# A change to a kernel

A Trainium2 kernel in raw Bass. Each change is traced through the code before it is run; then its result is given, and at the end why.

## The inputs

From the reference program:

~~~python
kernel_name = 'mk_lm_tower_d1_tok_ids1024_r4_21d450'
~~~

The reference program's inputs, by name, type and shape:

~~~text
x: int32 [32, 256]
L0_tok_codebook: float32 [2048, 256]
L0_tok_W1: float32 [256, 1024]
L0_tok_b1: float32 [1024]
L0_tok_W2: float32 [1024, 256]
L0_tok_b2: float32 [256]
L0_attn_q_w: float32 [1024, 256]
L0_attn_k_w: float32 [256, 256]
L0_attn_v_w: float32 [256, 256]
L0_attn_o_w: float32 [256, 1024]
L0_attn_dw_r: float32 [256, 1, 7]
L0_attn_pw_r: float32 [256, 256]
L0_attn_dw_i: float32 [256, 1, 7]
L0_attn_pw_i: float32 [256, 256]
L0_attn_gate_w: float32 [256, 256]
L0_attn_alpha_raw: float32 [1]
L0_ffn_gate_weight: float32 [64, 256]
L0_ffn_e_bias: float32 [64]
L0_ffn_w1: float32 [64, 128, 256]
L0_ffn_w2: float32 [64, 256, 128]
L0_ffn_w3: float32 [64, 128, 256]
L0_ffn_shared_gate: float32 [256, 256]
L0_ffn_shared_up: float32 [256, 256]
L0_ffn_shared_down: float32 [256, 256]
~~~

## The kernel

This version passes the check below. Parts that the changes do not touch are left out, as marked.

~~~python
from contextlib import ExitStack
import numpy as np
import concourse.bass as bass
from concourse import mybir
F32 = mybir.dt.float32
F16 = mybir.dt.float16
I32 = mybir.dt.int32
ALU = mybir.AluOpType
ACT = mybir.ActivationFunctionType
AX = mybir.AxisListType.X
P = 128
B, N, D = 32, 256, 256
T = B * N
TILES = T // P
DH = D // P
CODES, HID = 2048, 1024
HC = HID // P
CHUNK = 64
BINS = CHUNK // 2 + 1
LOW = 4
HIGH = BINS - LOW
TAPS = 7
PAD = TAPS - 1
# ... lines 24 to 27 left out
E, TOPK, NG, TG, FF, CAP = 64, 8, 8, 4, 128, 256
HALVES = CAP // P
XW = D + E
# ... lines 31 to 34 left out
CREDIT = 2
def finished(eng, sem, step):
    eng.wait_ge(sem, step + (1 + CREDIT))
def pool_finished(pool, k, sem, step):
    finished(pool, sem, step)
    pool.sem_inc(k.pool_waited, 1)
class Kept:
    pass
class Chain:
    def __init__(self, eng, sem):
        self.eng, self.sem, self.n = eng, sem, 0
    def mark(self, ins):
        ins.then_inc(self.sem, 1)
        self.n += 1
        return self.n
    def reach(self, n):
        self.eng.wait_ge(self.sem, n)
    def link(self, ins):
        self.reach(self.mark(ins))
    def restart(self):
        self.reach(self.n)
        self.eng.sem_clear(self.sem)
        self.n = 0
def shape_constants():
# ... lines 59 to 65 left out
    for c in range(2):
        rows = slice(c * CHUNK, (c + 1) * CHUNK)
# ... lines 68 to 74 left out
    rows = 4 * HIGH
# ... lines 76 to 93 left out
    before = (np.arange(NG)[None, :] < np.arange(NG)[:, None]).astype(float)
    tie = np.broadcast_to(np.stack([before, 1 - before]).reshape(1, 2 * NG * NG), (P, 2 * NG * NG))
    slot = np.broadcast_to(np.arange(CAP), (P, CAP))
    cols = np.zeros((P, 8))
# ... lines 98 to 104 left out
def build(nc, d, out, sizes):
    ctx = ExitStack()
    with ctx:
        def sb(name, shape, dt=F32):
            return ctx.enter_context(nc.sbuf_tensor(name, shape, dt))
# ... lines 110 to 112 left out
        k.dve_chain, k.act_chain, k.pool_chain = sem("dve_chain"), sem("act_chain"), sem("pool_chain")
        k.table = nc.dram_tensor("code_table", [CODES, 2 * D], F32)
        k.token_rows = nc.dram_tensor("token_rows", [T, XW], F32)
        k.z = sb("z", [P, TILES * D])
        k.const = sb("const", [P, sizes["c_f32"]])
        k.idft_high = sb("idft_high", [4 * HIGH, 2, 2, P])
        k.c16 = sb("c16", [P, sizes["c_f16"]], F16)
# ... lines 120 to 126 left out
        k.ident = part(P)
        k.tie = part(2 * NG * NG).rearrange("p (a g h) -> p a g h", a=2, g=NG)
        k.cols = part(8)
        k.slot_row, k.ident16, k.tile_col = k.c16[:, 0:CAP], k.c16[:, CAP:CAP + P], k.c16[:, CAP + P:CAP + P + 1]
        k.tri, k.ones = (k.c16[:, CAP + P + 2 + i * P:CAP + P + 2 + (i + 1) * P] for i in range(2))
        k.idx = sb("idx", [P, TILES], I32)
        k.alpha_raw = sb("alpha_raw", [P, 1])
        k.alpha = sb("alpha", [P, 1])
        k.low_T = sb("low_T", [P, DH, TILES * LOWC])
        k.att = sb("att", [P, GROUPS * D])
        k.counts = sb("counts", [P, 1 + E * TILES], F16)
        k.gather_idx = sb("gather_idx", [P, E, HALVES], I32)
        k.scatter_idx = sb("scatter_idx", [P, E, HALVES], I32)
        k.zeros = sb("zeros", [P, HALVES * D])[:, :]
        k.trash_zeroed, k.trash_stored, k.pool_waited = sem("trash_zeroed"), sem("trash_stored"), sem("pool_waited")
        stage_a(nc, d, k)
# ... lines 143 to 150 stand in the diff
    def __enter__(self):
        return self
    def __exit__(self, *a):
        return self.ctx.__exit__(*a)
    def sb(self, name, shape, dt=F32):
        return self.ctx.enter_context(self.nc.sbuf_tensor(f"{self.tag}_{name}", shape, dt))
    def bank(self, name, dt=F32):
        return self.ctx.enter_context(self.nc.psum_tensor(f"{self.tag}_ps_{name}", [P, 512], dt))
    def banks(self, name, n):
        return self.ctx.enter_context(self.nc.psum_tensor(f"{self.tag}_ps_{name}", [P, n, 512], F32))
    def sems(self, names):
        return [self.ctx.enter_context(self.nc.semaphore(f"{self.tag}_{n}")) for n in names.split()]
    def block(self):
        return self.ctx.enter_context(self.nc.Block())
def stage_a(nc, d, k):
    with Stage(nc, "a") as st:
        w_loaded, c_loaded = st.sems("w_loaded c_loaded")
        codes_loaded = st.sems("codes0 codes1 codes2 codes3")
        row_stored = st.sems("row_stored0 row_stored1")
        stages = st.sems("up_done gelu_done down_done row_read var_ready rstd_ready row_ready")
        up_done, gelu_done, down_done, row_read, var_ready, rstd_ready, row_ready = stages
        up = [st.bank(f"up{i}") for i in range(2)]
        down = [st.bank(f"down{i}") for i in range(2)]
# ... lines 174 to 182 left out
        rows = [zpart(2 * D) for _ in range(2)]
        stats = zpart(6)
        mv, veps, rstd = ([zpart(n) for _ in range(2)] for n in (2, 1, 1))
        block = st.block()
        @block.sync
        def _(sp):
            for s in stages:
                sp.sem_inc(s, CREDIT)
            sp.dma_start(w1, d["tok_W1"].rearrange("(c p) n -> p c n", p=P)).then_inc(w_loaded, 16)
            sp.dma_start(b1, d["tok_b1"]).then_inc(w_loaded, 16)
# ... lines 193 to 196 left out
            sp.dma_start(w2, d["tok_W2"].rearrange("(c p) n -> p c n", p=P)).then_inc(w_loaded, 16)
            sp.dma_start(b2, d["tok_b2"].partition_broadcast(P)).then_inc(w_loaded, 16)
# ... lines 199 to 204 left out
            with sp.Fori(0, 4) as g:
                for r in range(4):
                    finished(sp, row_ready, g * 4 + r)
                    sp.dma_start(k.table[bass.ds(g * 512 + r * P, P), :], rows[r % 2]).then_inc(row_stored[r % 2], 16)
# ... lines 209 to 211 left out
        def _(pe):
            pe.wait_ge(w_loaded, 16 * 4)
# ... lines 214 to 231 left out
        def _(act):
            act.wait_ge(w_loaded, 16 * 4)
            with act.Fori(0, 4) as g:
                for h in range(HC):
                    finished(act, up_done, g * HC + h)
                    if h == 0:
                        finished(act, down_done, g * 4 - 1)
                    nc.scalar.activation(hid[:, h, :], up[h % 2][:, :], ACT.Gelu_apprx_tanh,
                                         bias=b1[:, h:h + 1]).then_inc(gelu_done, 1)
            act.wait_ge(c_loaded, 16 * 5)
            nc.scalar.activation(k.alpha[:, 0:1], k.alpha_raw[:, :], ACT.Sigmoid)
        @block.gpsimd
        def _(pool):
            pool.wait_ge(c_loaded, 16 * 5)
            with pool.Fori(0, 8) as i:
                for par in range(2):
                    pool_finished(pool, k, var_ready, 2 * i + par)
                    nc.gpsimd.tensor_tensor(rstd[par], veps[par], k.cols[:, 4:5], ALU.pow).then_inc(rstd_ready, 1)
        @block.vector
        def _(dve):
            ch = Chain(dve, k.dve_chain)
            dve.wait_ge(w_loaded, 16 * 4)
            with dve.Fori(0, 4) as g:
                for r in range(4):
# ... lines 256 to 258 left out
                    nc.vector.tensor_tensor(row[:, D:2 * D], down[r % 2][:, 0:D], b2, ALU.add).then_inc(row_read, 1)
# ... lines 260 to 262 left out
                    nc.vector.tensor_scalar(veps[r % 2], mv[r % 2][:, 1:2], 1e-5, None, ALU.add).then_inc(var_ready, 1)
# ... lines 264 to 266 left out
                    nc.vector.tensor_tensor(row[:, D:2 * D], row[:, 0:D], row[:, D:2 * D], ALU.add).then_inc(row_ready, 1)
                ch.restart()
def stage_b(nc, d, k):
    with Stage(nc, "b") as st:
        w_loaded, pads_zeroed = st.sems("w_loaded pads_zeroed")
        rows_gathered = st.sems("rows_gathered0 rows_gathered1 rows_gathered2 rows_gathered3")
        idx_ready = st.sems("idx_ready")[0]
        stages = st.sems("dft_done gate_mm gate_turned mixed back_mm low_copied high_copied first_tap gate_ready gate_copied "
# ... lines 275 to 280 left out
        rows = [st.sb(f"rows{i}", [P, 2, 2 * D]) for i in range(4)]
# ... lines 282 to 287 left out
        gate = [st.sb(f"gate{i}", [P, 2 * D]) for i in range(4)]
        total = [st.sb(f"total{i}", [P, 2 * D]) for i in range(2)]
        spec_ps = st.banks("spec", 2)
        gate_ps, turn_ps = st.bank("gate"), st.bank("turn")
        mix_ps, back_ps = st.banks("mix", 2), st.banks("back", 2)
        block = st.block()
        BATCHES, PAIRS = B, B // 2
        @block.sync
        def _(sp):
            for s in stages:
                sp.sem_inc(s, CREDIT)
            sp.dma_start(pw[:, :, :, :], d["pw_T"].rearrange("r (c p) n -> p r c n", p=P)).then_inc(w_loaded, 16)
            sp.dma_start(gate_w[:, :, :], d["gate_wT"].rearrange("(c p) n -> p c n", p=P)).then_inc(w_loaded, 16)
            sp.dma_start(dw[:, :, :, :], d["dw"].rearrange("p (r c t) -> p r c t", r=2, c=DH)).then_inc(w_loaded, 16)
        @block.gpsimd
        def _(pool):
            def gather(s, slot):
                nc.gpsimd.tensor_copy(tile_idx[slot][:, :], k.idx[:, bass.ds(s * 2, 2)]).then_inc(idx_ready, 1)
                pool.wait_ge(idx_ready, s + 1)
                pool.sem_inc(k.pool_waited, 1)
                for t in range(2):
                    nc.gpsimd.indirect_dma_start(rows[slot][:, t, :], None, k.table[:, :],
                                                 bass.IndirectOffsetOnAxis(ap=tile_idx[slot][:, t:t + 1], axis=0),
                                                 bounds_check=CODES - 1).then_inc(rows_gathered[slot], 16)
# ... lines 312 to 322 left out
            def step(i, c, more=True):
                s = 4 * i + c
                slot = (c + 2) % 4
# ... lines 326 to 342 left out
        def _(pe):
            def spectrum(i, c):
                s, slot = 4 * i + c, c % 4
# ... lines 346 to 390 left out
            def body(i, j, last=PAIRS):
                pair, s = 2 * i + j, 4 * i + 2 * j
# ... lines 393 to 421 left out
        def _(act):
            def unpack(s, u, pair, pair_par):
# ... lines 424 to 427 left out
                for c in range(DH):
                    ins = nc.scalar.activation(high[pair_par][:, c, :, u, :, PAD:],
# ... lines 430 to 432 left out
            def tap0(s, pair, pair_par):
                finished(act, high_copied, s)
                finished(act, gelu_done, pair - 2)
                for c in range(DH):
                    for r in range(2):
                        last = nc.scalar.activation(conv[pair_par][:, c, r, :, :],
# ... lines 439 to 441 left out
            def gate_fn(s, u):
                finished(act, gate_mm, s)
                finished(act, gate_turned, s - 2)
                nc.scalar.activation(spread[u][:, :, :], gate_ps[:, 0:DH * 4].unsqueeze(2).to_broadcast([P, DH * 4, CHUNK]),
                                     ACT.Tanh, scale=0.5 / CHUNK).then_inc(gate_ready, 1)
# ... lines 447 to 463 left out
            def body(i, j, last=PAIRS):
                pair, s, nxt = 2 * i + j, 4 * i + 2 * j, (2 * j + 2) % 4
                if last > 2:
                    unpack(s + 4, 0, pair + 2, j % 2)
                mix_copy(s, 0)
                if last > 2:
                    unpack(s + 5, 1, pair + 2, j % 2)
                if last > 1:
                    gate_fn(s + 2, 0)
                mix_copy(s + 1, 1)
                if last > 2:
                    tap0(s + 5, pair + 2, j % 2)
                if last > 1:
                    gate_copy(s + 2, nxt)
                    gate_fn(s + 3, 1)
                    gate_copy(s + 3, nxt + 1)
                    gelu(pair + 1, (j + 1) % 2)
# ... lines 481 to 497 left out
        def _(dve):
            ch = Chain(dve, k.dve_chain)
            def convolve(pair, par):
                finished(dve, first_tap, pair)
                done = [0] * 4
# ... lines 503 to 521 left out
            def body(i, j, last=PAIRS):
                pair, s = 2 * i + j, 4 * i + 2 * j
                if last > 1:
                    convolve(pair + 1, (j + 1) % 2)
                for u in range(2):
                    sum_up(s + u, (2 * j + u) % 4)
# ... lines 528 to 541 left out
def stage_c(nc, d, k):
    with Stage(nc, "c") as st:
        w_loaded = st.sems("w_loaded")[0]
        stages = st.sems("rows_ready q_mm kv_mm q_copied kv_copied scores_mm biased max_ready exp_done normed turned "
                         "turned_act turned_dve values_mm values_act values_dve out_mm out_copied low_scaled")
# ... lines 547 to 552 left out
        rows = st.sb("rows", [P, DH, P])
# ... lines 554 to 565 left out
        block = st.block()
        INV = 1.0 / float(np.sqrt(HD))
        @block.sync
        def _(sp):
            for s in stages:
                sp.sem_inc(s, CREDIT)
            for w, name in ((q_w, "q_T"), (k_w, "k_T"), (v_w, "v_T"), (o_w, "o_T")):
                sp.dma_start(w[:, :, :], d[name].rearrange("(c p) n -> p c n", p=P)).then_inc(w_loaded, 16)
        @block.gpsimd
        def _(pool):
            with pool.Fori(0, GROUPS) as g:
                pool_finished(pool, k, kv_mm, g - 1)
                nc.gpsimd.tensor_copy(rows[:, :, :], k.low_T[:, :, bass.ds(g * P, P)]).then_inc(rows_ready, 1)
# ... lines 579 to 636 left out
        def _(act):
            with act.Fori(0, GROUPS) as g:
# ... lines 639 to 645 left out
                for n in range(4):
                    finished(act, max_ready, g * 4 + n)
                    for i in range(4):
                        ins = nc.scalar.activation(prob[:, n, i, :], prob[:, n, i, :], ACT.Exp, scale=INV,
# ... lines 650 to 661 left out
        def _(dve):
# ... lines 663 to 693 left out
def stage_d(nc, d, k, out):
    QT = 4
    STEPS = TILES // QT
    QE = QT * E
    with Stage(nc, "d") as st:
        w_loaded, counts_zeroed = st.sems("w_loaded counts_zeroed")
        rows_stored = st.sems("rows_stored0 rows_stored1")
        out_stored = st.sems("out_stored0 out_stored1")
        stages = st.sems("low_mm h_ready var_ready rstd_ready x_ready turned xT_ready route_mm scores_ready chosen counts_mm "
# ... lines 703 to 707 left out
        down = st.sb("down", [P, DH, D])
# ... lines 709 to 711 left out
        xT = [st.sb(f"xT{i}", [P, DH, QT * P]) for i in range(2)]
# ... lines 713 to 726 left out
        before = st.sb("before", [P, E], F16)
        wsum, winv = st.sb("wsum", [P, QT]), st.sb("winv", [P, QT])
        silu = [st.sb(f"silu{i}", [P, QT * P]) for i in range(2)]
        hidden = [st.sb(f"hidden{i}", [P, QT * P]) for i in range(2)]
        res = [st.sb(f"res{i}", [P, QT, D]) for i in range(2)]
        low_ps, x_ps = st.banks("low", 2), st.banks("x", 2)
        route_ps, count_ps = st.bank("route"), st.bank("count")
        gate_ps, up_ps = st.bank("gate"), st.bank("up")
        block = st.block()
        @block.sync
        def _(sp):
# ... lines 738 to 756 left out
        def _(pool):
            pool.wait_ge(k.trash_zeroed, 1)
            pool.dma_start(out[T:T + CAP, :].rearrange("(t p) n -> p t n", p=P),
                           k.zeros.rearrange("p (t n) -> p t n", t=HALVES)).then_inc(k.trash_stored, 16)
            with pool.Fori(0, STEPS) as s:
                pool_finished(pool, k, var_ready, s)
                nc.gpsimd.tensor_tensor(rstd[:, :], veps[:, :], k.cols[:, 4:5].to_broadcast([P, QT]), ALU.pow
                                        ).then_inc(rstd_ready, 1)
            pool.wait_ge(k.trash_stored, 16)
        @block.tensor
        def _(pe):
            def step(i, par):
# ... lines 769 to 787 left out
                for f in range(2):
# ... lines 789 to 793 left out
                    mm.then_inc(up_mm, 1)
# ... lines 795 to 799 left out
                mm.then_inc(down_mm, 1)
# ... lines 801 to 809 left out
                mm.then_inc(counts_mm, 1)
            pe.wait_ge(w_loaded, 16 * 4)
# ... lines 812 to 816 left out
        def _(act):
            with act.Fori(0, STEPS // 2) as i:
                for par in range(2):
                    s = 2 * i + par
                    finished(act, turned, s)
                    finished(act, down_mm, s - 2)
                    nc.scalar.activation(xT[par][:, :, :].rearrange("p c n -> p (c n)"),
                                         x_ps[:, :, :].rearrange("p c n -> p (c n)"), ACT.Copy).then_inc(xT_ready, 1)
                    finished(act, route_mm, s)
                    finished(act, chosen, s - 1)
                    finished(act, rows_ready, s - 1)
                    nc.scalar.activation(scores[:, :], route_ps[:, 0:QE], ACT.Sigmoid).then_inc(scores_ready, 1)
                    for f in range(2):
                        finished(act, up_mm, s * 2 + f)
                        finished(act, hidden_ready, s * 2 + (f - 2))
                        nc.scalar.activation(silu[f][:, :], gate_ps[:, :], ACT.Sigmoid).then_inc(silu_done, 1)
        @block.vector
        def _(dve):
# ... lines 835 to 837 left out
            def token_norm(s, par):
# ... lines 839 to 843 left out
                nc.vector.tensor_copy(veps[:, :], k.cols[:, 4:5].to_broadcast([P, QT])).then_inc(h_ready, 1)
# ... lines 845 to 852 left out
                nc.vector.tensor_scalar(veps[:, :], mv[:, :, 1], 1e-5, None, ALU.add).then_inc(var_ready, 1)
                finished(dve, rstd_ready, s)
                dve.wait_ge(rows_stored[par], (s - par) * 8)
                for t in range(QT):
                    ins = nc.vector.tensor_scalar(x[par][:, t, 0:D], h[par][:, t, :], mv[:, t, 0:1], rstd[:, t:t + 1],
                                                  ALU.subtract, ALU.mult)
                ins.then_inc(x_ready, 1)
            def choose(s, par):
# ... lines 861 to 874 left out
                for t in range(QT):
                    other = gs[:, t, :].unsqueeze(1).to_broadcast([P, NG, NG])
                    own = gs[:, t, :].unsqueeze(2).to_broadcast([P, NG, NG])
# ... lines 878 to 900 left out
            def weights(s, par):
# ... lines 902 to 907 left out
                nc.vector.scalar_tensor_tensor(out=w, in0=w, scalar=SCALE, in1=winv[:, :].unsqueeze(2).to_broadcast([P, QT, E]),
                                               op0=ALU.mult, op1=ALU.mult).then_inc(rows_ready, 1)
            def shared_expert(s, par):
                for f in range(2):
                    finished(dve, silu_done, s * 2 + f)
                    finished(dve, down_mm, s - 1)
                    ch.link(tt(silu[f][:, :], gate_ps[:, :], silu[f][:, :], ALU.mult))
                    tt(hidden[f][:, :], up_ps[:, :], silu[f][:, :], ALU.mult).then_inc(hidden_ready, 1)
            def count(s):
                finished(dve, counts_mm, s)
                to = k.counts[:, 1:].rearrange("p (e t) -> p t e", e=E)[:, bass.ds(s * QT, QT), :]
                nc.vector.tensor_scalar(to, count_ps[:, 0:QE].rearrange("p (t e) -> p t e", t=QT), COUNT_MAX, None, ALU.min
                                        ).then_inc(counted, 1)
                ch.link(nc.vector.tensor_reduce(sel_sum[:, :], sel[:, :].rearrange("p (t e) -> p e t", t=QT), AX, ALU.add))
                tt(before[:, :], before[:, :], sel_sum[:, :], ALU.add).then_inc(total_ready, 1)
            ch.link(nc.vector.memset(k.zeros, 0.0))
            nc.vector.memset(before[:, :], 0.0).then_inc(counts_zeroed, 1)
            nc.vector.memset(k.counts[:, 0:1], 0.0).then_inc(counts_zeroed, 1)
            nc.vector.memset(l3[:, :], 0.0).then_inc(k.trash_zeroed, 1)
            ch.restart()
            dve.wait_ge(w_loaded, 16 * 4)
            with dve.Fori(0, STEPS // 2) as i:
                for par in range(2):
                    s = 2 * i + par
                    token_norm(s, par)
                    shared_expert(s, par)
                    choose(s, par)
                    weights(s, par)
                    finished(dve, down_mm, s)
                    dve.wait_ge(out_stored[par], i * 16)
                    for b in range(2):
                        ins = tt(res[par][:, 2 * b:2 * b + 2, :].rearrange("p t n -> p (t n)"), x_ps[:, b, :],
                                 h[par][:, 2 * b:2 * b + 2, :].rearrange("p t n -> p (t n)"), ALU.add)
# ... lines 941 to 1192 stand in the diff
       ("q_T", [D, NH * HD], F32), ("k_T", [D, NKV * 2 * HD], F32), ("v_T", [D, NKV * HD], F32), ("o_T", [NH * HD, D], F32),
       ("route_T", [D, E], F32), ("e_bias", [1, E], F32), ("shared_T", [D, 2 * D], F32), ("down_T", [D, D], F32),
       ("experts", [E, P, 3 * D], F32)]
def kernel(x, L0_tok_codebook, L0_tok_W1, L0_tok_b1, L0_tok_W2, L0_tok_b2, L0_attn_q_w, L0_attn_k_w, L0_attn_v_w,
           L0_attn_o_w, L0_attn_dw_r, L0_attn_pw_r, L0_attn_dw_i, L0_attn_pw_i, L0_attn_gate_w, L0_attn_alpha_raw,
           L0_ffn_gate_weight, L0_ffn_e_bias, L0_ffn_w1, L0_ffn_w2, L0_ffn_w3, L0_ffn_shared_gate, L0_ffn_shared_up,
           L0_ffn_shared_down):
    import numpy as _np
    import concourse.bacc as _bacc
    from concourse.bass_utils import run_bass_kernel_spmd as _run
    def c(a):
        return _np.ascontiguousarray(a)
    def a_(a):
        return _np.asarray(a)
    f32, high, f16 = shape_constants()
    dw = _np.stack([a_(L0_attn_dw_r)[:, 0], a_(L0_attn_dw_i)[:, 0]]).reshape(2, DH, P, TAPS).transpose(2, 0, 1, 3)
    k_T = a_(L0_attn_k_w).reshape(NKV, 1, HD, D).repeat(2, 1).reshape(NKV * 2 * HD, D).T
    w1, w3 = (a_(w).transpose(0, 2, 1).reshape(E, DH, P, FF).transpose(0, 2, 1, 3).reshape(E, P, DH * FF)
              for w in (L0_ffn_w1, L0_ffn_w3))
    w2 = a_(L0_ffn_w2).transpose(0, 2, 1)
    arrays = {
        "x": c(a_(x).reshape(TILES, P).T), "codes_T": c(a_(L0_tok_codebook).T), "tok_W1": c(L0_tok_W1),
        "tok_b1": c(a_(L0_tok_b1).reshape(HC, P).T), "tok_W2": c(L0_tok_W2), "tok_b2": c(a_(L0_tok_b2).reshape(1, D)),
        "alpha_raw": c(a_(L0_attn_alpha_raw).reshape(1, 1)),
        "pw_T": c(_np.stack([a_(L0_attn_pw_r).T, a_(L0_attn_pw_i).T])), "gate_wT": c(a_(L0_attn_gate_w).T),
        "dw": c(dw.reshape(P, -1)), "q_T": c(a_(L0_attn_q_w).T), "k_T": c(k_T), "v_T": c(a_(L0_attn_v_w).T),
# ... lines 1219 to 1235 left out
~~~

## The check

Each version is built for the chip and then run in the instruction-level simulator with its race detector on. The run must end, and the outputs must be finite and agree with the reference within bounds. A version can fail by a data race, a semaphore race, a deadlock, NaN or inf, wrong values, a read of memory that it has not written, or a refusal by the build. The simulator fills memory that was never written with NaN and refuses most reads of bytes that still belong to an earlier tile. The race detector takes semaphore waits and drains, with what follows from them, as order. Queue order serves between TensorE's matmuls and transposes, except in the row-tile case below; on another engine it does not order a compute instruction's write after an earlier compute instruction's read, whatever the distance. It also counts as data races, when nothing orders them, two engines on one PSUM bank and 32-partition quadrant, reads included; two matmuls from different row tiles of one tiling mode into one bank and quadrant; and two Pool instructions in which different Q7 cores both read or both write the same 16 partitions, the cores being counted from each operand's start partition. A wait on an engine's compute instruction covers its earlier compute instructions. Most reads of SBUF or PSUM bytes last written under another tensor's name are refused, padding included.

## Change 1, to the kernel above

~~~diff
--- before.py
+++ after.py
@@ -143,8 +143,7 @@
         stage_b(nc, d, k)
         stage_c(nc, d, k)
         stage_d(nc, d, k, out)
-        stage_e(nc, d, k)
-        stage_f(nc, d, k, out)
+        stage_e(nc, d, k, out)
 class Stage:
     def __init__(self, nc, tag):
         self.nc, self.tag, self.ctx = nc, tag, ExitStack()
@@ -941,252 +940,277 @@
                     ins.then_inc(out_ready, 1)
                     count(s)
                 ch.restart()
-def stage_e(nc, d, k):
-    STEPS = E // 2
+def stage_e(nc, d, k, out):
+    PAIRS, LEAD, AHEAD, ROUND = E // 2, 4, 3, 4
+    LOOPS = (PAIRS - LEAD) // 2
     with Stage(nc, "e") as st:
-        stages = st.sems("counts_mm copied bounds_ready tile_found picked compared indices_ready col_ready")
-        counts_mm, copied, bounds_ready, tile_found, picked, compared, indices_ready, col_ready = stages
-        cts = [st.sb(f"cts{i}", [P, P], F16) for i in range(2)]
-        bounds = [st.sb(f"bounds{i}", [P, 2]) for i in range(2)]
-        hot = [st.sb(f"hot{i}", [P, CAP], F16) for i in range(2)]
+        w_loaded = st.sems("w_loaded0 w_loaded1 w_loaded2 w_loaded3")
+        gathered = st.sems("gathered0 gathered1 gathered2 gathered3")
+        added = st.sems("added0 added1")
+        gi_ready, si_ready = st.sems("gi_ready si_ready")
+        stages = st.sems("indices_ready counts_mm counts_copied bounds_ready tile_found picked compared turned xT_ready "
+                         "gate_mm up_mm gate_ready hidden_ready down_mm weights_ready scaled")
+        (indices_ready, counts_mm, counts_copied, bounds_ready, tile_found, picked, compared, turned, xT_ready,
+         gate_mm, up_mm, gate_ready, hidden_ready, down_mm, weights_ready, scaled) = stages
+        cts = st.sb("cts", [P, P], F16)
+        bounds = st.sb("bounds", [P, 2])
+        hot = st.sb("hot", [P, CAP], F16)
         below = st.sb("below", [P, 2, HALVES, P])
         fine = st.sb("fine", [P, 2 * HALVES])
         token = st.sb("token", [P, 2 * HALVES])
         empty = st.sb("empty", [P, 2 * HALVES])
-        col_ps = [st.bank(f"col{i}") for i in range(2)]
-        pick_ps = [st.banks(f"pick{i}", 2) for i in range(2)]
-        block = st.block()
-        @block.sync
-        def _(sp):
-            for s in stages:
-                sp.sem_inc(s, CREDIT)
-        @block.tensor
-        def _(pe):
-            def columns(s, par):
-                finished(pe, copied, s - 2)
-                finished(pe, bounds_ready, s - 2)
-                now = k.counts[:, bass.ds(s * P + 1, P)]
-                last = k.counts[:, bass.ds(s * P, P)]
-                nc.tensor.matmul(col_ps[par][:, 0:P], now, k.ident16, start=True, stop=True)
-                nc.tensor.matmul(col_ps[par][:, P:P + 1], last, k.ident16[:, P - 1:P], start=True, stop=True
-                                 ).then_inc(counts_mm, 1)
-            def pick(s, par):
-                finished(pe, tile_found, s)
-                finished(pe, copied, s)
-                finished(pe, compared, s - 2)
-                for e in range(2):
-                    rows = slice(e * TILES, (e + 1) * TILES)
-                    for hf in range(HALVES):
-                        w = hot[par][rows, hf * P:(hf + 1) * P]
-                        nc.tensor.matmul(pick_ps[par][:, e, hf * P:(hf + 1) * P], w, cts[par][rows, :], start=True, stop=True)
-                        mm = nc.tensor.matmul(pick_ps[par][:, e, CAP + hf:CAP + hf + 1], w, k.tile_col[rows, :],
-                                              start=True, stop=True)
-                mm.then_inc(picked, 1)
-            columns(0, 0)
-            with pe.Fori(0, STEPS // 2 - 1) as i:
-                for par in range(2):
-                    s = 2 * i + par
-                    columns(s + 1, 1 - par)
-                    pick(s, par)
-            columns(STEPS - 1, 1)
-            pick(STEPS - 2, 0)
-            pick(STEPS - 1, 1)
-        @block.scalar
-        def _(act):
-            with act.Fori(0, STEPS // 2) as i:
-                for par in range(2):
-                    s = 2 * i + par
-                    finished(act, counts_mm, s)
-                    finished(act, tile_found, s - 2)
-                    nc.scalar.activation(bounds[par][:, 0:1], col_ps[par][:, P - 1:P], ACT.Copy)
-                    nc.scalar.activation(bounds[par][:, 1:2], col_ps[par][:, P:P + 1], ACT.Copy, scale=k.cols[:, 5:6]
-                                         ).then_inc(bounds_ready, 1)
-                    finished(act, picked, s - 2)
-                    nc.scalar.activation(cts[par][:, :], col_ps[par][:, 0:P], ACT.Copy).then_inc(copied, 1)
-        @block.vector
-        def _(dve):
-            ch = Chain(dve, k.dve_chain)
-            def find_tile(s, par):
-                finished(dve, bounds_ready, s)
-                finished(dve, picked, s - 2)
-                ch.link(nc.vector.tensor_scalar(hot[par][:, :], k.slot_row, bounds[par][:, 1:2], None, ALU.is_ge))
-                nc.vector.scalar_tensor_tensor(out=hot[par][:, :], in0=k.slot_row, scalar=bounds[par][:, 0:1],
-                                               in1=hot[par][:, :], op0=ALU.is_lt, op1=ALU.mult).then_inc(tile_found, 1)
-            def find_token(s, par):
-                finished(dve, picked, s)
-                for hf in range(HALVES):
-                    ch.mark(nc.vector.tensor_scalar(below[:, :, hf, :], pick_ps[par][:, :, hf * P:(hf + 1) * P],
-                                                    k.cols[:, hf:hf + 1], None, ALU.is_le))
-                ch.reach(ch.n)
-                ch.link(nc.vector.tensor_reduce(fine[:, :], below[:, :, :, :].rearrange("p e h n -> p (e h) n"), AX, ALU.add))
-                ch.mark(nc.vector.tensor_scalar(empty[:, :], fine[:, :], P - 0.5, None, ALU.is_ge))
-                nc.vector.scalar_tensor_tensor(out=token[:, :].rearrange("p (e h) -> p e h", e=2),
-                                               in0=pick_ps[par][:, :, CAP:CAP + HALVES], scalar=float(P),
-                                               in1=fine[:, :].rearrange("p (e h) -> p e h", e=2),
-                                               op0=ALU.mult, op1=ALU.add).then_inc(compared, 1)
-                finished(dve, compared, s)
-                ch.reach(ch.n)
-                pair = token[:, :].rearrange("p (e h) -> p e h", e=2)
-                ch.mark(nc.vector.tensor_copy(k.gather_idx[:, bass.ds(2 * s, 2), :], pair))
-                ch.link(nc.vector.tensor_tensor(empty[:, :].rearrange("p (e h) -> p e h", e=2),
-                                                empty[:, :].rearrange("p (e h) -> p e h", e=2),
-                                                k.cols[:, 2:4].unsqueeze(1).to_broadcast([P, 2, HALVES]), ALU.mult))
-                nc.vector.tensor_tensor(k.scatter_idx[:, bass.ds(2 * s, 2), :], pair,
-                                        empty[:, :].rearrange("p (e h) -> p e h", e=2), ALU.add).then_inc(indices_ready, 1)
-            find_tile(0, 0)
-            ch.restart()
-            with dve.Fori(0, STEPS // 2 - 1) as i:
-                for par in range(2):
-                    s = 2 * i + par
-                    find_tile(s + 1, 1 - par)
-                    find_token(s, par)
-                ch.restart()
-            find_tile(STEPS - 1, 1)
-            find_token(STEPS - 2, 0)
-            find_token(STEPS - 1, 1)
-            ch.restart()
-def stage_f(nc, d, k, out):
-    with Stage(nc, "f") as st:
-        w_loaded = st.sems("w_loaded0 w_loaded1")
-        gathered = st.sems("gathered0 gathered1")
-        added = st.sems("added0 added1")
-        gi_ready, si_ready = st.sems("gi_ready si_ready")
-        stages = st.sems("turned xT_ready up_mm gate_ready hidden_ready down_mm weights_ready scaled")
-        turned, xT_ready, up_mm, gate_ready, hidden_ready, down_mm, weights_ready, scaled = stages
-        w = [st.sb(f"w{i}", [P, 3 * D]) for i in range(2)]
-        x = [st.sb(f"x{i}", [P, HALVES, XW]) for i in range(2)]
-        gi = [st.sb(f"gi{i}", [P, HALVES], I32) for i in range(2)]
+        w = [st.sb(f"w{i}", [P, 3 * D]) for i in range(ROUND)]
+        x = [st.sb(f"x{i}", [P, HALVES, XW]) for i in range(ROUND)]
+        gi = [st.sb(f"gi{i}", [P, HALVES], I32) for i in range(ROUND)]
         si = [st.sb(f"si{i}", [P, HALVES], I32) for i in range(2)]
         xT = [st.sb(f"xT{i}", [P, DH, CAP]) for i in range(2)]
         gate = [st.sb(f"gate{i}", [P, CAP]) for i in range(2)]
         hidden = [st.sb(f"hidden{i}", [P, CAP]) for i in range(2)]
         wcol = [st.sb(f"wcol{i}", [P, HALVES]) for i in range(2)]
         y = [st.sb(f"y{i}", [P, HALVES, D]) for i in range(2)]
-        x_ps, up_ps, down_ps = ([st.bank(f"{n}{i}") for i in range(2)] for n in ("x", "up", "down"))
+        x_ps = [st.bank(f"x{i}") for i in range(2)]
+        gate_ps, up_ps, down_ps, col_ps = (st.bank(n) for n in ("gate", "up", "down", "col"))
+        pick_ps = st.banks("pick", 2)
         block = st.block()
+        def seen(s_sems, i, c):
+            return s_sems[c % ROUND], 32 * i + 32 * (c // ROUND + 1)
         @block.sync
         def _(sp):
             for s in stages:
                 sp.sem_inc(s, CREDIT)
-            with sp.Fori(0, E // 2) as i:
-                for par in range(2):
-                    finished(sp, down_mm, 2 * i + (par - 2))
-                    sp.dma_start(w[par][:, :], d["experts"][bass.ds(2 * i + par, 1), :, :].rearrange("a p n -> p (a n)")
-                                 ).then_inc(w_loaded[par], 16)
+            def load(i, c):
+                sp.dma_start(w[c][:, :], d["experts"][bass.ds(ROUND * i + c, 1), :, :].rearrange("a p n -> p (a n)")
+                             ).then_inc(w_loaded[c], 16)
+            for c in range(ROUND):
+                load(0, c)
+            with sp.Fori(1, E // ROUND) as i:
+                for c in range(ROUND):
+                    finished(sp, down_mm, ROUND * i + (c - ROUND))
+                    load(i, c)
         @block.gpsimd
         def _(pool):
-            def gather(s, par):
-                pool_finished(pool, k, weights_ready, s - 2)
-                pool_finished(pool, k, turned, s - 2)
-                nc.gpsimd.tensor_copy(gi[par][:, :], k.gather_idx[:, bass.ds(s, 1), :].rearrange("p a h -> p (a h)")
+            def gather(i, c):
+                s, slot = ROUND * i + c, c % ROUND
+                pool_finished(pool, k, indices_ready, (ROUND // 2) * i + c // 2)
+                if not (isinstance(s, int) and s < ROUND):
+                    pool_finished(pool, k, weights_ready, s - ROUND)
+                    pool_finished(pool, k, turned, s - ROUND)
+                nc.gpsimd.tensor_copy(gi[slot][:, :], k.gather_idx[:, bass.ds(s, 1), :].rearrange("p a h -> p (a h)")
                                       ).then_inc(gi_ready, 1)
                 pool.wait_ge(gi_ready, s + 1)
                 pool.sem_inc(k.pool_waited, 1)
                 for hf in range(HALVES):
-                    nc.gpsimd.indirect_dma_start(x[par][:, hf, :], None, k.token_rows[:, :],
-                                                 bass.IndirectOffsetOnAxis(ap=gi[par][:, hf:hf + 1], axis=0),
-                                                 bounds_check=T - 1).then_inc(gathered[par], 16)
-            def add(s, par, before, own):
+                    nc.gpsimd.indirect_dma_start(x[slot][:, hf, :], None, k.token_rows[:, :],
+                                                 bass.IndirectOffsetOnAxis(ap=gi[slot][:, hf:hf + 1], axis=0),
+                                                 bounds_check=T - 1).then_inc(gathered[slot], 16)
+            def add(i, c):
+                s, par = ROUND * i + c, c % 2
                 nc.gpsimd.tensor_copy(si[par][:, :], k.scatter_idx[:, bass.ds(s, 1), :].rearrange("p a h -> p (a h)")
                                       ).then_inc(si_ready, 1)
                 pool.wait_ge(si_ready, s + 1)
                 pool.sem_inc(k.pool_waited, 1)
                 pool_finished(pool, k, scaled, s)
-                pool.wait_ge(added[1 - par], before)
-                pool.sem_inc(k.pool_waited, 1)
+                if not (isinstance(s, int) and s == 0):
+                    pool.wait_ge(added[1 - par], 64 * i + 32 * ((c + 1) // 2))
+                    pool.sem_inc(k.pool_waited, 1)
                 for hf in range(HALVES):
                     nc.gpsimd.indirect_dma_start(out[:, :], bass.IndirectOffsetOnAxis(ap=si[par][:, hf:hf + 1], axis=0),
                                                  y[par][:, hf, :], None, bounds_check=T + CAP - 1, compute_op=ALU.add
                                                  ).then_inc(added[par], 16)
-            gather(0, 0)
-            gather(1, 1)
-            with pool.Fori(0, E // 2 - 1) as i:
-                add(2 * i, 0, 32 * i, 32 * i)
-                gather(2 * i + 2, 0)
-                add(2 * i + 1, 1, 32 * i + 32, 32 * i)
-                gather(2 * i + 3, 1)
-            n = E // 2 - 1
-            add(E - 2, 0, 32 * n, 32 * n)
-            add(E - 1, 1, 32 * n + 32, 32 * n)
-            pool.wait_ge(added[0], 32 * (n + 1))
-            pool.wait_ge(added[1], 32 * (n + 1))
+            for c in range(AHEAD):
+                gather(0, c)
+            for c in range(ROUND):
+                gather(0, c + AHEAD)
+                add(0, c)
+            with pool.Fori(1, LOOPS) as i:
+                for c in range(ROUND):
+                    gather(i, c + AHEAD)
+                    add(i, c)
+            for c in range(2 * ROUND):
+                if c + AHEAD < 2 * ROUND:
+                    gather(LOOPS, c + AHEAD)
+                add(LOOPS, c)
+            for s in added:
+                pool.wait_ge(s, 32 * (E // 2))
         @block.tensor
         def _(pe):
-            def turn(s, par, i):
-                pe.wait_ge(gathered[par], i * 32 + 32)
+            def columns(q):
+                finished(pe, counts_copied, q - 1)
+                now = k.counts[:, bass.ds(q * P + 1, P)]
+                last = k.counts[:, bass.ds(q * P, P)]
+                nc.tensor.matmul(col_ps[:, 0:P], now, k.ident16, start=True, stop=True)
+                nc.tensor.matmul(col_ps[:, P:P + 1], last, k.ident16[:, P - 1:P], start=True, stop=True
+                                 ).then_inc(counts_mm, 1)
+            def pick(q):
+                finished(pe, tile_found, q)
+                finished(pe, counts_copied, q)
+                finished(pe, compared, q - 1)
+                for e in range(2):
+                    rows = slice(e * TILES, (e + 1) * TILES)
+                    for hf in range(HALVES):
+                        one = hot[rows, hf * P:(hf + 1) * P]
+                        nc.tensor.matmul(pick_ps[:, e, hf * P:(hf + 1) * P], one, cts[rows, :], start=True, stop=True)
+                        mm = nc.tensor.matmul(pick_ps[:, e, CAP + hf:CAP + hf + 1], one, k.tile_col[rows, :],
+                                              start=True, stop=True)
+                mm.then_inc(picked, 1)
+            def turn(i, c):
+                s, slot, par = ROUND * i + c, c % ROUND, c % 2
+                pe.wait_ge(*seen(gathered, i, c))
                 finished(pe, xT_ready, s - 2)
                 for hf in range(HALVES):
-                    for c in range(DH):
-                        mm = nc.tensor.transpose(x_ps[par][:, c * CAP + hf * P:c * CAP + (hf + 1) * P],
-                                                 x[par][:, hf, c * P:(c + 1) * P], k.ident)
+                    for h in range(DH):
+                        mm = nc.tensor.transpose(x_ps[par][:, h * CAP + hf * P:h * CAP + (hf + 1) * P],
+                                                 x[slot][:, hf, h * P:(h + 1) * P], k.ident)
                 mm.then_inc(turned, 1)
-            def expand(s, par, i):
+            def expand(i, c):
+                s, slot, par = ROUND * i + c, c % ROUND, c % 2
                 finished(pe, xT_ready, s)
-                finished(pe, hidden_ready, s - 2)
-                pe.wait_ge(w_loaded[par], i * 16 + 16)
-                for m in range(2):
-                    for c in range(DH):
-                        mm = nc.tensor.matmul(up_ps[par][:, m * CAP:(m + 1) * CAP],
-                                              w[par][:, m * D + c * FF:m * D + (c + 1) * FF], xT[par][:, c, :],
-                                              start=c == 0, stop=c == DH - 1)
-                mm.then_inc(up_mm, 1)
-            def contract(s, par):
+                finished(pe, hidden_ready, s - 1)
+                pe.wait_ge(w_loaded[slot], 16 * i + 16 * (c // ROUND + 1))
+                for m, (ps, done) in enumerate(((gate_ps, gate_mm), (up_ps, up_mm))):
+                    for h in range(DH):
+                        mm = nc.tensor.matmul(ps[:, 0:CAP], w[slot][:, m * D + h * FF:m * D + (h + 1) * FF], xT[par][:, h, :],
+                                              start=h == 0, stop=h == DH - 1)
+                    mm.then_inc(done, 1)
+            def contract(i, c):
+                s, slot, par = ROUND * i + c, c % ROUND, c % 2
                 finished(pe, hidden_ready, s)
-                finished(pe, scaled, s - 2)
+                finished(pe, scaled, s - 1)
                 for hf in range(HALVES):
-                    mm = nc.tensor.matmul(down_ps[par][:, hf * D:(hf + 1) * D], hidden[par][:, hf * P:(hf + 1) * P],
-                                          w[par][:, 2 * D:3 * D], start=True, stop=True)
+                    mm = nc.tensor.matmul(down_ps[:, hf * D:(hf + 1) * D], hidden[par][:, hf * P:(hf + 1) * P],
+                                          w[slot][:, 2 * D:3 * D], start=True, stop=True)
                 mm.then_inc(down_mm, 1)
-            turn(0, 0, 0)
-            expand(0, 0, 0)
-            with pe.Fori(0, E // 2 - 1) as i:
-                turn(2 * i + 1, 1, i)
-                contract(2 * i, 0)
-                expand(2 * i + 1, 1, i)
-                turn(2 * i + 2, 0, i + 1)
-                contract(2 * i + 1, 1)
-                expand(2 * i + 2, 0, i + 1)
-            turn(E - 1, 1, E // 2 - 1)
-            contract(E - 2, 0)
-            expand(E - 1, 1, E // 2 - 1)
-            contract(E - 1, 1)
+            def body(i, c, slots=True, more=True):
+                if more:
+                    turn(i, c + 1)
+                if slots:
+                    (columns if c % 2 == 0 else pick)(2 * i + (c // 2 + LEAD))
+                contract(i, c)
+                if more:
+                    expand(i, c + 1)
+            for q in range(LEAD):
+                columns(q)
+                pick(q)
+            turn(0, 0)
+            expand(0, 0)
+            with pe.Fori(0, LOOPS) as i:
+                for c in range(ROUND):
+                    body(i, c)
+            for c in range(2 * ROUND):
+                body(LOOPS, c, slots=False, more=c < 2 * ROUND - 1)
         @block.scalar
         def _(act):
-            def scale(s, par, i):
+            def column_copies(q):
+                finished(act, counts_mm, q)
+                finished(act, tile_found, q - 1)
+                nc.scalar.activation(bounds[:, 0:1], col_ps[:, P - 1:P], ACT.Copy)
+                nc.scalar.activation(bounds[:, 1:2], col_ps[:, P:P + 1], ACT.Copy, scale=k.cols[:, 5:6]
+                                     ).then_inc(bounds_ready, 1)
+                finished(act, picked, q - 1)
+                nc.scalar.activation(cts[:, :], col_ps[:, 0:P], ACT.Copy).then_inc(counts_copied, 1)
+            def turn_copy(s, par):
+                finished(act, turned, s)
+                finished(act, up_mm, s - 2)
+                nc.scalar.activation(xT[par][:, :, :].rearrange("p c n -> p (c n)"), x_ps[par][:, :], ACT.Copy
+                                     ).then_inc(xT_ready, 1)
+            def gate_fn(s, par):
+                finished(act, gate_mm, s)
+                finished(act, hidden_ready, s - 2)
+                nc.scalar.activation(gate[par][:, :], gate_ps[:, 0:CAP], ACT.Sigmoid).then_inc(gate_ready, 1)
+            def scale(i, c):
+                s, par = ROUND * i + c, c % 2
                 finished(act, down_mm, s)
                 finished(act, weights_ready, s)
-                act.wait_ge(added[par], i * 32)
+                if not (isinstance(s, int) and s < 2):
+                    act.wait_ge(added[par], 64 * i + 32 * (c // 2))
                 for hf in range(HALVES):
-                    ins = nc.scalar.activation(y[par][:, hf, :], down_ps[par][:, hf * D:(hf + 1) * D], ACT.Copy,
+                    ins = nc.scalar.activation(y[par][:, hf, :], down_ps[:, hf * D:(hf + 1) * D], ACT.Copy,
                                                scale=wcol[par][:, hf:hf + 1])
                 ins.then_inc(scaled, 1)
-            with act.Fori(0, E // 2) as i:
-                for par in range(2):
-                    s = 2 * i + par
-                    finished(act, turned, s)
-                    finished(act, up_mm, s - 2)
-                    nc.scalar.activation(xT[par][:, :, :].rearrange("p c n -> p (c n)"), x_ps[par][:, :], ACT.Copy
-                                         ).then_inc(xT_ready, 1)
-                    finished(act, up_mm, s)
-                    finished(act, hidden_ready, s - 2)
-                    nc.scalar.activation(gate[par][:, :], up_ps[par][:, 0:CAP], ACT.Sigmoid).then_inc(gate_ready, 1)
-                    scale(s, par, i)
+            def body(i, c, slots=True, more=True):
+                s = ROUND * i + c
+                if more:
+                    turn_copy(s + 1, (c + 1) % 2)
+                if slots and c % 2 == 0:
+                    column_copies(2 * i + (c // 2 + LEAD))
+                scale(i, c)
+                if more:
+                    gate_fn(s + 1, (c + 1) % 2)
+            for q in range(LEAD):
+                column_copies(q)
+            turn_copy(0, 0)
+            gate_fn(0, 0)
+            for c in range(ROUND):
+                body(0, c)
+            with act.Fori(1, LOOPS) as i:
+                for c in range(ROUND):
+                    body(i, c)
+            for c in range(2 * ROUND):
+                body(LOOPS, c, slots=False, more=c < 2 * ROUND - 1)
         @block.vector
         def _(dve):
             ch = Chain(dve, k.dve_chain)
-            with dve.Fori(0, E // 2) as i:
-                for par in range(2):
-                    s = 2 * i + par
-                    dve.wait_ge(gathered[par], i * 32 + 32)
-                    finished(dve, scaled, s - 2)
-                    nc.vector.tensor_copy(wcol[par][:, :], x[par][:, :, bass.ds(2 * i + (D + par), 1)]
-                                          .rearrange("p h a -> p (h a)")).then_inc(weights_ready, 1)
-                    finished(dve, gate_ready, s)
-                    finished(dve, down_mm, s - 2)
-                    ch.link(nc.vector.tensor_tensor(gate[par][:, :], up_ps[par][:, 0:CAP], gate[par][:, :], ALU.mult))
-                    nc.vector.tensor_tensor(hidden[par][:, :], up_ps[par][:, CAP:2 * CAP], gate[par][:, :], ALU.mult
-                                            ).then_inc(hidden_ready, 1)
+            def find_tile(q):
+                finished(dve, bounds_ready, q)
+                finished(dve, picked, q - 1)
+                ch.link(nc.vector.tensor_scalar(hot[:, :], k.slot_row, bounds[:, 1:2], None, ALU.is_ge))
+                nc.vector.scalar_tensor_tensor(out=hot[:, :], in0=k.slot_row, scalar=bounds[:, 0:1],
+                                               in1=hot[:, :], op0=ALU.is_lt, op1=ALU.mult).then_inc(tile_found, 1)
+            def find_token(q):
+                finished(dve, picked, q)
+                for hf in range(HALVES):
+                    ch.mark(nc.vector.tensor_scalar(below[:, :, hf, :], pick_ps[:, :, hf * P:(hf + 1) * P],
+                                                    k.cols[:, hf:hf + 1], None, ALU.is_le))
+                ch.reach(ch.n)
+                ch.link(nc.vector.tensor_reduce(fine[:, :], below[:, :, :, :].rearrange("p e h n -> p (e h) n"), AX, ALU.add))
+                ch.mark(nc.vector.tensor_scalar(empty[:, :], fine[:, :], P - 0.5, None, ALU.is_ge))
+                nc.vector.scalar_tensor_tensor(out=token[:, :].rearrange("p (e h) -> p e h", e=2),
+                                               in0=pick_ps[:, :, CAP:CAP + HALVES], scalar=float(P),
+                                               in1=fine[:, :].rearrange("p (e h) -> p e h", e=2),
+                                               op0=ALU.mult, op1=ALU.add).then_inc(compared, 1)
+                finished(dve, compared, q)
+                ch.reach(ch.n)
+                pair = token[:, :].rearrange("p (e h) -> p e h", e=2)
+                ch.mark(nc.vector.tensor_copy(k.gather_idx[:, bass.ds(2 * q, 2), :], pair))
+                ch.link(nc.vector.tensor_tensor(empty[:, :].rearrange("p (e h) -> p e h", e=2),
+                                                empty[:, :].rearrange("p (e h) -> p e h", e=2),
+                                                k.cols[:, 2:4].unsqueeze(1).to_broadcast([P, 2, HALVES]), ALU.mult))
+                nc.vector.tensor_tensor(k.scatter_idx[:, bass.ds(2 * q, 2), :], pair,
+                                        empty[:, :].rearrange("p (e h) -> p e h", e=2), ALU.add).then_inc(indices_ready, 1)
+            def weight_columns(i, c):
+                s, slot, par = ROUND * i + c, c % ROUND, c % 2
+                dve.wait_ge(*seen(gathered, i, c))
+                finished(dve, scaled, s - 2)
+                nc.vector.tensor_copy(wcol[par][:, :], x[slot][:, :, bass.ds(s + D, 1)].rearrange("p h a -> p (h a)")
+                                      ).then_inc(weights_ready, 1)
+            def act_mul(i, c):
+                s, par = ROUND * i + c, c % 2
+                finished(dve, gate_ready, s)
+                finished(dve, down_mm, s - 2)
+                ch.link(nc.vector.tensor_tensor(gate[par][:, :], gate_ps[:, 0:CAP], gate[par][:, :], ALU.mult))
+                finished(dve, up_mm, s)
+                nc.vector.tensor_tensor(hidden[par][:, :], up_ps[:, 0:CAP], gate[par][:, :], ALU.mult
+                                        ).then_inc(hidden_ready, 1)
+            def body(i, c, slots=True, more=True):
+                if more:
+                    weight_columns(i, c + 1)
+                if slots:
+                    (find_tile if c % 2 == 0 else find_token)(2 * i + (c // 2 + LEAD))
+                if more:
+                    act_mul(i, c + 1)
+            for q in range(LEAD):
+                find_tile(q)
+                find_token(q)
+            weight_columns(0, 0)
+            act_mul(0, 0)
+            ch.restart()
+            with dve.Fori(0, LOOPS) as i:
+                for c in range(ROUND):
+                    body(i, c)
                 ch.restart()
+            for c in range(2 * ROUND):
+                body(LOOPS, c, slots=False, more=c < 2 * ROUND - 1)
+            ch.restart()
 _IN = [("x", [P, TILES], I32), ("codes_T", [D, CODES], F32), ("tok_W1", [D, HID], F32), ("tok_b1", [P, HC], F32),
        ("tok_W2", [HID, D], F32), ("tok_b2", [1, D], F32), ("alpha_raw", [1, 1], F32),
        ("pw_T", [2, D, D], F32), ("gate_wT", [D, D], F32), ("dw", [P, 2 * DH * TAPS], F32),
~~~

### Trace

1. The hunks, in order.
 - Hunk 1: `stage_e(nc, d, k)` and `stage_f(nc, d, k, out)` become one `stage_e(nc, d, k, out)`, in one Block.
 - Hunk 2, setup: `w`, `x`, `gi` and the semaphores `w_loaded` and `gathered` go from 2 to 4 slots. `cts`, `bounds`, `hot` and the PSUM tiles `col`, `pick`, `up`, `down` become single, and `gate_ps` is new.
 - SP: four expert loads up front, then `Fori(1, 16)`.
 - Pool: gathers run 3 experts ahead and wait on `indices_ready`; adds follow.
 - PE, ACT, DVE: index work for pairs 0..3 comes first; the rest is interleaved in `body`.

2. Trip counts. PAIRS=32 and LOOPS=14. The PE and DVE loops cover experts 0..55, and the tail `range(8)` at i=14 covers 56..63. Pairs are 4 + 2*14 = 32, the last `2*13+1+4` = 31. ACT peels i=0 and then runs 1..13. Pool gathers 0..2, then 3..6 peeled, then up to 4*13+6 = 58 in the loop, and 59..63 in the tail. Each expert and pair occurs once on each engine.

3. Space. PSUM: `x` 2, `gate`, `up`, `down`, `col` 4, `pick` 2, so 8 banks, exactly all of them. SBUF for the stage is about 38 KB (w 12288, x 10240, xT, y 4096 each, gate, hidden, below 2048 each, small ones). Stage d alone declares `xT` 8192, `silu`+`hidden` 8192, `res` 8192, with `h` and `x` of like size, so the new stage is no larger than one that already fits.

4. Does a gather see its indices? `gather(i, c)` waits `indices_ready` for pair 2i + c//2. At s=6 that is pair 3, value 6, made before DVE's loop. In trip i the furthest gather is 4i+6, pair 2i+3, which DVE's trip i-1 made as 2(i-1)+5. The wait covers the earlier `gather_idx` copy, since a wait on an engine's compute instruction covers its earlier compute instructions. `add(s)` reads `scatter_idx` after that same Pool wait. Closed.

5. Reuse of the `x` slot. Gather s=4 waits `weights_ready` and `turned` of 0, the only two readers (DVE column, PE transposes). The guard drops the wait only for s<4, where no earlier tenant exists. The `gathered` count: s=4i+c gives 32*i + 32*(c//4+1); s=60 is i=14, c=4: 448+64 = 512, the 16th gather of slot 0. Increments of the next gather on that semaphore cannot start until both waiters have passed. `gi[slot]` is free too, since `weights_ready` follows the DMA's completion. Closed.

6. The adds. `added[1-par]` at s=1 waits 32; at s=2, `added[1]`: 32*(3//2)=32, which is add 1. At s=63 (i=14,c=7), `added[0]`: 896+128 = 1024, all 32 even adds. The accumulates of different experts are therefore serial, as the Trainium skill's DMA page requires for accumulating DMAs on the same bytes. `si[par]` is rewritten by add s; add s-1 already waited for add s-2. ACT's `scale` waits 64*i+32*(c//2): s=2 gives 32, s=63 gives 992 = 31 adds, which frees `y[par]`. Closed.

7. Single index buffers. `bounds`: ACT writes q after `tile_found` q-1, DVE's last reader. `cts`: after `picked` q-1. `hot`: DVE waits `picked` q-1. `col_ps`: `columns(q)` waits `counts_copied` q-1, ACT's last read of that bank. `pick_ps`: `pick(q)` waits `compared` q-1, DVE's last read. All five hold.

8. Row tiles. `hot[rows]` uses partitions 0..63 for e=0 and 64..127 for e=1. Could both hit one bank? The output is `pick_ps[:, e, ...]`, one bank per e, so each row tile keeps its own bank. Each matmul is its own group, so the bit clearing of `start` harms no sum.

9. Reuse inside DVE. `empty` and `token` are read by the unchained `scatter_idx` write of q-1. `find_tile(q)` links through a later DVE instruction, and `find_token(q)` does `ch.reach(ch.n)` after `below`; both waits cover the earlier read before `empty` and `token` are overwritten. `below` and `fine` are covered by the `link` and by `finished(dve, compared, q)`. `ch.restart()` stands before the loop, at the end of each trip and at the end, so the chain's fixed values match each trip, and each clear follows `reach`.

10. Single FFN banks. `expand(s)` waits `hidden_ready` s-1. That DVE multiply is after its read of `gate_ps`, which itself waited `gate_ready` s-1, so ACT's read is ordered as well. After `gate_mm`, PE writes `up_ps` while ACT reads `gate_ps`: different banks. DVE reads `gate_ps` only after ACT's `gate_ready` and `up_ps` only after `up_mm`. `contract(s)` waits `scaled` s-1 for `down_ps`. `x_ps[par]` waits `xT_ready` s-2; `xT[par]` waits `up_mm` s-2. `gate[par]` waits `hidden_ready` s-2, `hidden[par]` waits `down_mm` s-2, `wcol[par]` waits `scaled` s-2. Closed.

11. Weights. `load` for s waits `down_mm` s-4, and PE order puts `expand(s-4)` before it. PE waits 16*i+16*(c//4+1): s=63 gives 224+32 = 256, 16 loads. Closed.

12. Deadlock, prologue. PE `columns(0)` -> ACT `bounds_ready` -> DVE `tile_found` -> PE `pick(0)` -> DVE `find_token(0)` -> Pool. ACT's `column_copies(1)` needs `tile_found` and `picked` of 0 only. Then `turn(0)` needs gather 0, and `gate_fn(0)`, `act_mul(0)` follow `expand(0)`. No cycle.

13. Deadlock, steady trip, even c. PE does `turn(s+1)`, `columns(q)`, `contract(s)`, `expand(s+1)`. `contract(s)` needs `hidden_ready` s, from DVE's preceding `act_mul(s)`. ACT's `column_copies(q)` needs `tile_found` q-1 from an earlier body; then `scale(s)` and `gate_fn(s+1)` follow. DVE's `find_tile(q)` needs `bounds_ready` q, before ACT's `scale`. For odd c, `pick(q)` uses what the even body made. Pool: `turn(s+1)` needs gather s+1, issued before add s-2; that gather needs `turned` s-3. `scale(s)` needs add s-2, which needs `scaled` s-2. All edges go backwards.

14. Credits. The lowest waits are `s - 2` at 0 (value 1) and `q - 1` at 0 (value 2), both met by CREDIT. The `s - ROUND` waits, which would go to -1, are guarded. SP's loop starts at i=1, so `ROUND*i + (c-ROUND)` is never negative.

15. Does merging expose `token_rows` to gathers earlier? The semaphores `rows_stored` and `out_stored` belong to stage d; its closing SP lines are left out. No later stage of the passing version could wait on them, so its order had to be settled inside stage d. The new reads still come after that Block.

16. Operands: `x[slot][:, :, bass.ds(s + D, 1)]` reaches column 256+63 = 319 < 320. Pool touches only SBUF and DRAM. The gather fills all 320 columns of each half, so PE and DVE read written bytes. Weight slices m*D+h*FF match the earlier layout.

17. Weighing. No fault was found. The riskiest access is the single `gate_ps`/`up_ps` pair shared by PE, ACT and DVE; `finished(pe, hidden_ready, s - 1)` together with `finished(dve, gate_ready, s)` closes it. What remains open is register use in the longer loops. The forecast is that the version passes.

Verdict before the run: it passes the check (chance of passing: 88 in 100).

### Result

The version passed the check.

## Why change 1 passed

A near version failed with a semaphore race:

~~~text
SemaphoreRace: DVE (I-3836) increments semaphore 207:e_indices_ready from 4 to 5 and is not ordered after Pool (I-2650)'s wait for it >= 3, which can be met by SP (I-2592) (incremented it to 2) and also by this update: on hardware the wait may pass after either.
~~~

From that version to this one:

~~~diff
--- before.py
+++ after.py
@@ -949,7 +949,7 @@
         added = st.sems("added0 added1")
         gi_ready, si_ready = st.sems("gi_ready si_ready")
-        stages = st.sems("counts_mm counts_copied bounds_ready tile_found picked compared indices_ready turned xT_ready "
+        stages = st.sems("indices_ready counts_mm counts_copied bounds_ready tile_found picked compared turned xT_ready "
                          "gate_mm up_mm gate_ready hidden_ready down_mm weights_ready scaled")
-        (counts_mm, counts_copied, bounds_ready, tile_found, picked, compared, indices_ready, turned, xT_ready,
+        (indices_ready, counts_mm, counts_copied, bounds_ready, tile_found, picked, compared, turned, xT_ready,
          gate_mm, up_mm, gate_ready, hidden_ready, down_mm, weights_ready, scaled) = stages
         cts = st.sb("cts", [P, P], F16)
~~~

Pool's first wait, `pool_finished(pool, k, indices_ready, (ROUND // 2) * i + c // 2)`, asks for 3: SP's CREDIT of 2 plus DVE's first increment. DVE is not held back by Pool while it makes the four lead pairs. If SP's credit could come late, three DVE increments alone would also meet 3. That fits the near version's message: Pool's wait >= 3, SP's increment to 2, and DVE's third increment, from 4 to 5.

The rule is that an increment which a wait did not count, and which could help to meet it in place of one that it counted, must be ordered after that wait or after the increments that it counted; the message reports one ordered after neither.

SP gives the credits in list order with `for s in stages`. Of the semaphores in `stages`, DVE in its lead waits only on `bounds_ready`, `picked` and `compared`. The near version listed `indices_ready` after these three, so those waits said nothing about its credit.

Now it stands first. `finished(dve, bounds_ready, q)` needs 3 at q=0, which takes SP's credit on `bounds_ready` and ACT's first increment, since ACT's second pair waits for `tile_found`. SP gives the `indices_ready` credit before the one on `bounds_ready`, so it is then done before DVE's first increment. Only the increment from 2 to 3 can meet Pool's first wait.

A late credit would make Pool wait longer, not start early (not run).

On a chip. No chip run of this version is shown, and a pass in the simulator leaves that open.

The trace in hindsight. The forecast was right, but the trace missed the narrowest risk. Step 4 checked the index values and step 14 the credit amounts; neither asked whether SP's credit on `indices_ready` is ordered before DVE's increments, which is what the near version's run shows to matter.

Step 12 is false in "`column_copies(1)` needs `tile_found` and `picked` of 0 only": it also waits `finished(act, counts_mm, q)`, so it needs `columns(1)`. That still gives no cycle, because `columns(1)` waits only for `counts_copied` 0 and stands on PE behind `pick(0)`, which needs pair 0's work alone.

Step 2 is inexact in "The PE and DVE loops cover experts 0..55": DVE's `body` works on expert s+1, so its loop covers 1..56 and its tail 57..63, with expert 0 before the loop; PE's `turn` and `expand` are shifted in the same way. Each expert still occurs once.

Step 3's size of stage d's `h` and `x` and step 15's closing of stage d rested on left-out lines. The pass settles both for the check, and with them the open doubt about registers in step 17.

To carry over. When semaphores start with credits from another engine and a producer may run several increments ahead of its waiter, check that the producer's own earlier waits cover that credit; here the order of the names in `stages` decides it.
